# A change to a kernel

A Trainium2 kernel in Tile for eight cores. Each change is traced through the code before it is run; then its result is given, and at the end why.

## The inputs

From the reference program:

~~~python
kernel_name = 'mk_conv_preact_d4_conv_nhwc16_8ad157'
~~~

The reference program's inputs, by name, type and shape, before any split over the cores:

~~~text
x: bfloat16 [4, 32, 32, 16]
L0_conv_M: bfloat16 [32, 32, 1, 32, 32, 1]
L0_conv_W: bfloat16 [32, 32, 1, 32, 32, 1]
L0_conv_G: bfloat16 [32, 32, 3, 3, 16, 16]
L1_conv_M: bfloat16 [32, 32, 1, 32, 32, 1]
L1_conv_W: bfloat16 [32, 32, 1, 32, 32, 1]
L1_conv_G: bfloat16 [32, 32, 3, 3, 16, 16]
L2_conv_W0: bfloat16 [64, 16]
L2_conv_b0: bfloat16 [16]
L2_conv_W1: bfloat16 [80, 16]
L2_conv_b1: bfloat16 [16]
L2_conv_W2: bfloat16 [48, 16]
L2_conv_b2: bfloat16 [16]
L3_conv_M: bfloat16 [32, 32, 1, 32, 32, 1]
L3_conv_Wp: bfloat16 [32, 32, 1, 32, 32, 1]
L3_conv_G: bfloat16 [32, 32, 3, 3, 16, 16]
~~~

## The kernel

This version passes the check below.

~~~python
import numpy as np
import concourse.bass as bass
from concourse import mybir
BF = mybir.dt.bfloat16
F32 = mybir.dt.float32
U32 = mybir.dt.uint32
A = mybir.AluOpType
AF = mybir.ActivationFunctionType
AX = mybir.AxisListType
ALL = [list(range(8))]
def input_shard_spec():
    ax = ("core_a", "core_b", "hbm")
    d = {"x": (None, ax, None, None)}
    for l, names in ((0, "MWG"), (1, "MWG"), (3, ("M", "Wp", "G"))):
        for n in names:
            d[f"L{l}_conv_{n}"] = (ax, None, None, None, None, None)
    return d
def consts():
    p = np.arange(128)
    ident = np.eye(128, dtype=np.float32)
    c = p % 16
    pair = ((c[:, None] // 2) == (c[None, :] // 2)) & ((p[:, None] // 16) == (p[None, :] // 16))
    pair = pair.astype(np.float32) / 2048.0
    return np.concatenate([ident, pair], axis=1)
def consts2():
    p = np.arange(128)
    jb, op = p // 32, (p // 16) % 2
    sgn = np.where(op == 0, 1.0, -1.0)[:, None]
    mA = np.stack([jb == 0, jb == 2], 1)
    mB = np.stack([jb == 1, jb == 3], 1)
    mC = np.stack([jb < 0, jb == 1], 1)
    gi, gh = p // 32, (p // 16) % 2
    gm = (gi[:, None, None] == np.arange(4)[None, :, None]) & (gh[:, None, None] == np.arange(2)[None, None, :])
    rm = jb[:, None] == np.arange(4)[None, :]
    j = 8 * jb[:, None, None] + np.arange(8)[None, None, :]
    m2 = j >= np.arange(32)[None, :, None]
    parts = [sgn, mA, mB, mC, gm.reshape(128, 8), rm, m2.reshape(128, 256), -sgn]
    return np.concatenate([np.asarray(q, np.float32) for q in parts], axis=1)
def rowmasks():
    i, j = np.arange(32)[:, None], np.arange(32)[None, :]
    fill = np.where(j >= i, 3e38, -1e30)
    rst = np.where(j > i, 3e38, -3e38)
    return np.stack([fill, rst], 0).reshape(2, 8, 128).transpose(1, 0, 2).astype(np.float32).copy()
def kernel(tc, ins, outs):
    nc = tc.nc
    out = outs[0]
    LAYERS = [("L0_conv_M", "L0_conv_W", "L0_conv_G"), ("L1_conv_M", "L1_conv_W", "L1_conv_G"), ("L3_conv_M", "L3_conv_Wp", "L3_conv_G")]
    cpool = tc.tile_pool(name="cpool", bufs=1)
    wpool = tc.tile_pool(name="wpool", bufs=2)
    work = tc.tile_pool(name="work", bufs=3)
    dram = tc.tile_pool(name="dram", bufs=2, space=bass.MemoryType.DRAM)
    psum = tc.tile_pool(name="psum", bufs=7, space=bass.MemoryType.PSUM)
    with cpool as cp, wpool as wp, work as wk, psum as pp, tc.tile_pool(name="mpsum", bufs=1, space=bass.MemoryType.PSUM) as mp, dram as dp, tc.manual_schedule():
        serial = [0]
        born = {}
        def live(v):
            assert serial[0] - born[id(v)][0] <= 6, serial[0] - born[id(v)][0]
            return v
        def ps(shape, dt=F32):
            v = ps_(shape, dt)
            serial[0] += 1
            born[id(v)] = (serial[0], v)
            return v
        def ps_(shape, dt):
            n = 1
            for s in shape[1:]:
                n *= s
            t = pp.tile([128, 2048 // mybir.dt.size(dt)], dt, name="blk", tag="blk")
            v = t[: shape[0], :n]
            if len(shape) == 3:
                v = v.rearrange("p (a b) -> p a b", a=shape[1])
            elif len(shape) == 4:
                v = v.rearrange("p (a b c) -> p a b c", a=shape[1], b=shape[2])
            return v
        pid = nc.partition_id()
        misc = mp.tile([128, 512], F32, name="misc")
        cst_np, cst2_np = consts(), consts2()
        rmk_np = rowmasks()
        cst_d = nc.inline_tensor(cst_np)
        cst2_d = nc.inline_tensor(cst2_np)
        rmk_d = nc.inline_tensor(rmk_np)
        cst = cp.tile([128, cst_np.shape[1]], F32, name="cst")
        cst2 = cp.tile([128, cst2_np.shape[1]], F32, name="cst2")
        rmk = cp.tile([128, 2, 128], F32, name="rmk")
        ident, pair = cst[:, 0:128], cst[:, 128:256]
        sgn, mA, mB, mC = cst2[:, 0:1], cst2[:, 1:3], cst2[:, 3:5], cst2[:, 5:7]
        gmask, rmask, mask2, nsgn = cst2[:, 7:15], cst2[:, 15:19], cst2[:, 19:275], cst2[:, 275:276]
        identb = cp.tile([128, 128], BF, name="identb")
        mhalf = cp.tile([128, 1], F32, name="mhalf")
        epst = cp.tile([128, 1], F32, name="epst")
        xr = [cp.tile([128, 8, 16], F32, name=f"xr{b}") for b in range(4)]
        xin = cp.tile([128, 4, 16], BF, name="xin")
        XF = 1160
        X1 = [cp.tile([128, XF], BF, name=f"X1_{b}") for b in range(4)]
        X2 = [cp.tile([128, XF], BF, name=f"X2_{b}") for b in range(4)]
        X0 = [cp.tile([64, XF], BF, name=f"X0_{b}") for b in range(4)]
        send = [cp.tile([64, 4, 34], BF, name=f"send{i}") for i in range(4)]
        inpT = [cp.tile([128, 8, 16], BF, name=f"inpT{b}") for b in range(4)]
        stg = [cp.tile([128, 8, 2], F32, name=f"stg{b}") for b in range(4)]
        g5s = [cp.tile([128, 5, 2048], BF, name=f"g5_{i}") for i in range(2)]
        r4s = [cp.tile([128, 8, 32], F32, name=f"r4_{b}") for b in range(4)]
        rm4s = [cp.tile([128, 33, 8], BF, name=f"rm4_{b}") for b in range(4)]
        wfs = [cp.tile([128, 4, 128], BF, name=f"wf{s}") for s in range(2)]
        mask2b = cp.tile([128, 256], BF, name="mask2b")
        every = [cp.tile([128, 8, 16], BF, name=f"every{b}") for b in range(4)]
        pace = [None]
        def sdma(o, i):
            d = nc.sync.dma_start(o, i)
            if pace[0] is not None:
                tc.add_manual_dep(d.ins, pace[0].ins.name, mybir.DependencyInfo(mybir.DependencyClass.Sync, mybir.DependencyReason.SCHED_ONLY), reason="pace")
        def load_layer(li, res):
            mn, wn, gn = LAYERS[li]
            gt = wp.tile([128, 9, 256], BF, name="gt")
            gsrc = ins[gn][:, :, :, :, :, :].rearrange("h w a b c f -> (h w) (a b) (c f)")
            for k in range(3):
                sdma(gt[:, 3 * k : 3 * k + 3], gsrc[:, 3 * k : 3 * k + 3])
            mt = wp.tile([128, 1024], BF, name="mt")
            wb = wp.tile([128, 1024], BF, name="wb")
            if li:
                yield 2.4
            sdma(mt[:], ins[mn][:, :, :, :, :, :].rearrange("h w a y x d -> (h w) (a y x d)"))
            sdma(wb[:], ins[wn][:, :, :, :, :, :].rearrange("h w a y x d -> (h w) (a y x d)"))
            g5 = g5s[li % 2]
            if li:
                yield 2.4
            gf = gt[:].rearrange("p t x -> p (t x)")
            gtT = wp.tile([128, 18, 128], BF, name="gtT")
            gd = dp.tile([9, 256, 128], BF, name="gd")
            gv = gd[:].rearrange("t (u p) i -> p (t u) i", u=2)
            cen = gf[:, 1024 : 1024 + 272].rearrange("p (c f) -> p c f", f=17)[:, :, 0]
            nc.vector.tensor_scalar(out=cen, in0=cen, scalar1=-1.0, scalar2=None, op0=A.add)
            for g in range(3):
                pm = ps([128, 6, 128], BF)
                for k in range(6):
                    nc.tensor.transpose(pm[:, k, :], gf[:, 128 * (6 * g + k) : 128 * (6 * g + k) + 128], identb[:])
                o = gtT[:, 6 * g : 6 * g + 6, :]
                if g == 1:
                    nc.vector.tensor_copy(o, pm)
                else:
                    nc.scalar.activation(o, pm, AF.Copy)
                sdma(gv[:, 6 * g : 6 * g + 6], o)
                if li:
                    yield 3.2
            for hf in range(2 if li == 0 else 1):
                cs = slice(1024 * hf, 1024 * hf + 1024) if li == 0 else slice(0, 2048)
                n = cs.stop - cs.start
                for p5, h, tap in [(0, 0, 0), (0, 1, 1), (3, 0, 2), (1, 0, 3), (1, 1, 4), (3, 1, 5), (2, 0, 6), (2, 1, 7), (4, 0, 8)]:
                    sdma(g5[h::2, p5, cs], gd[tap].rearrange("(c f) i -> c (f i)", f=16)[:, cs].unsqueeze(0).broadcast_to([4, 16, n]))
                    if li:
                        yield 2.4
                if li == 0:
                    yield 0
            MT = wp.tile([128, 8, 128], BF, name="MT")
            pmt = ps([128, 8, 128], BF)
            for k in range(8):
                nc.tensor.transpose(pmt[:, k, :], mt[:, 128 * k : 128 * k + 128], identb[:])
            nc.scalar.activation(MT[:], live(pmt), AF.Copy)
            res.update(wb=wb, g5=g5, MT=MT)
        L2W = {}
        def load_l2():
            W0, W1, W2 = ins["L2_conv_W0"], ins["L2_conv_W1"], ins["L2_conv_W2"]
            b0, b1, b2 = ins["L2_conv_b0"], ins["L2_conv_b1"], ins["L2_conv_b2"]
            nc.sync.dma_start(cst2[:], cst2_d[:, :])
            nc.sync.dma_start(rmk[:], rmk_d[bass.ds(pid, 1), :, :].broadcast_to([128, 2, 128]))
            stb = cp.tile([128, 7, 16], BF, name="stb")
            for k, src in enumerate([W0[0:32, :], W0[32:64, :], W1[16:48, :], W1[48:80, :], W2[16:48, :]]):
                nc.sync.dma_start(stb[:, k, :], src.unsqueeze(0).broadcast_to([4, 32, 16]))
            for k, src in ((5, W1[0:16, :]), (6, W2[0:16, :])):
                nc.sync.dma_start(stb[:, k, :], src.unsqueeze(0).broadcast_to([8, 16, 16]))
            bb = cp.tile([128, 2], BF, name="bb")
            nc.sync.dma_start(bb[:, 0:1], b0[:].unsqueeze(0).broadcast_to([8, 16]).unsqueeze(2))
            nc.sync.dma_start(bb[:, 1:2], b1[:].unsqueeze(0).broadcast_to([8, 16]).unsqueeze(2))
            b2t = cp.tile([1, 16], BF, name="b2t")
            nc.sync.dma_start(b2t[:], b2[:].unsqueeze(0))
            yield 12.0
            nc.vector.tensor_copy(mask2b[:], mask2)
            ones = cp.tile([1, 128], BF, name="ones")
            nc.vector.memset(ones[:], 1.0)
            for b in range(4):
                nc.vector.memset(rm4s[b][:, 32, :], 0.0)
            bf32 = cp.tile([128, 2], F32, name="bf32")
            nc.vector.tensor_copy(bf32[:], bb[:])
            sg = cp.tile([128, 5, 16], BF, name="sg")
            nc.vector.tensor_scalar(out=sg[:], in0=stb[:, 0:5, :], scalar1=sgn, scalar2=None, op0=A.mult)
            yield 0.8
            def bc(k):
                return sg[:, k, :].unsqueeze(1).unsqueeze(1)
            wr = []
            for s, k in ((0, 1), (1, 3)):
                trip = []
                for n, m in (("A", mA), ("B", mB), ("C", mC)):
                    w = cp.tile([128, 4, 2, 16], BF, name=f"wr{s}{n}")
                    nc.vector.tensor_tensor(out=w[:], in0=bc(k).broadcast_to([128, 4, 2, 16]), in1=m.unsqueeze(1).unsqueeze(3).broadcast_to([128, 4, 2, 16]), op=A.mult)
                    trip.append(w)
                    yield 0.8
                wr.append(trip)
            wf = []
            for s, k in ((0, 0), (1, 2)):
                w = wfs[s]
                for i in range(4):
                    nc.vector.tensor_copy(w[:, i, 32 * i : 32 * i + 32].rearrange("p (a b) -> p a b", a=2), sg[:, k, :].unsqueeze(1).broadcast_to([128, 2, 16]))
                wf.append(w)
                yield 0.8
            wg = []
            gm = gmask.rearrange("p (i n) -> p i n", n=2)
            for n in range(2):
                w = cp.tile([128, 4, 2, 16], BF, name=f"wg{n}")
                nc.vector.tensor_tensor(out=w[:], in0=stb[:, 5, :].unsqueeze(1).unsqueeze(1).broadcast_to([128, 4, 2, 16]), in1=gm[:, :, n].unsqueeze(2).unsqueeze(3).broadcast_to([128, 4, 2, 16]), op=A.mult)
                wg.append(w)
                yield 0.8
            L2W.update(wr=wr, wf=wf, wg=wg, w2a=stb[:, 6, :], w2r=sg[:, 4, :], b=bf32, b2=b2t, ones=ones)
        def bcast(dst_tile, pairs, stream):
            with tc.collective(replica_groups=ALL, shared_outs=[t[:] for t in dst_tile], sems=1, stream=stream) as cc:
                (r,) = cc.sems
                n = 0
                for d, s in pairs:
                    n += cc.remote_dma_broadcast_einops(d, s, remote_sem=r, repeat="R p f -> S p R f")
                cc.wait_inc(r, n, acquire=[t[:] for t in dst_tile])
        def stats(b, res, rows=False):
            T = misc[:, 128 * (b % 2) : 128 * (b % 2) + 128]
            nc.tensor.matmul(T, lhsT=xr[b][:].rearrange("p r c -> p (r c)"), rhs=ident, start=True, stop=True)
            Tr = wk.tile([128, 128], F32, name=f"Tr{b}", bufs=1)
            junk = wk.tile([128, 128], BF, name=f"junks{b}", bufs=1)
            st = wk.tile([128, 2], F32, name=f"st{b}", bufs=1)
            nc.scalar.activation(Tr[:], T, AF.Copy, accum_out=st[:, 0:1])
            nc.scalar.activation(junk[:], T, AF.Square, accum_out=st[:, 1:2])
            if rows:
                s2 = wk.tile([128, 128], F32, name=f"s2{b}", bufs=1)
                nc.vector.scalar_tensor_tensor(out=s2[:], in0=T, scalar=sgn, in1=rmk[:, 0, :], op0=A.mult, op1=A.min)
                s3 = wk.tile([128, 4, 32], F32, name=f"s3{b}", bufs=1)
                nc.vector.tensor_tensor_scan(out=s3[:].rearrange("p i j -> p (i j)"), data0=rmk[:, 1, :], data1=s2[:], initial=-1e30, op0=A.min, op1=A.max)
                s4 = wk.tile([128, 4, 8], F32, name=f"s4{b}", bufs=1)
                for jb in range(4):
                    q = slice(32 * jb, 32 * jb + 32)
                    nc.vector.tensor_copy(s4[q], s3[q, :, 8 * jb : 8 * jb + 8])
                yield 1.2
                bcast([stg[b], r4s[b]], [(stg[b][:], st[:]), (r4s[b][:], s4[:].rearrange("p i j -> p (i j)"))], b % 2)
            else:
                yield 0.8
                bcast([stg[b]], [(stg[b][:], st[:])], b % 2)
            yield RT
            pst = misc[:, 256 + 16 * b : 272 + 16 * b]
            nc.tensor.matmul(pst, lhsT=pair, rhs=stg[b][:].rearrange("p r s -> p (r s)"), start=True, stop=True)
            m = wk.tile([128, 2], F32, name=f"m{b}", bufs=1)
            nc.vector.tensor_reduce(out=m[:], in_=pst.rearrange("p (r s) -> p s r", s=2), op=A.add, axis=AX.X)
            v = wk.tile([128, 1], F32, name=f"v{b}", bufs=1)
            yield 0.4
            nc.vector.scalar_tensor_tensor(out=v[:], in0=m[:, 0:1], scalar=m[:, 0:1], in1=m[:, 1:2], op0=A.mult, op1=A.subtract)
            yield 0.4
            nc.vector.tensor_scalar(out=v[:], in0=v[:], scalar1=0.0, scalar2=-1.0, op0=A.min, op1=A.mult)
            yield 1.2
            rs = wk.tile([128, 1], F32, name=f"rs{b}", bufs=1)
            nc.gpsimd.tensor_tensor(out=v[:], in0=v[:], in1=epst[:], op=A.add)
            nc.gpsimd.tensor_tensor(out=rs[:], in0=v[:], in1=mhalf[:], op=A.pow)
            if rows:
                rf = r4s[b][:].rearrange("p r f -> p (r f)")
                for d in (8, 16, 32, 64, 128):
                    nc.vector.tensor_tensor(out=rf[:, 0 : 256 - d], in0=rf[:, 0 : 256 - d], in1=rf[:, d:256], op=A.max)
                    yield 0.4
            yield POW
            nb = wk.tile([128, 1], F32, name=f"nb{b}", bufs=1)
            nc.vector.scalar_tensor_tensor(out=nb[:], in0=m[:, 0:1], scalar=nsgn if rows else -1.0, in1=rs[:], op0=A.mult, op1=A.mult)
            res.update(Tr=Tr, rs=rs, nb=nb)
        def exchange(b):
            res = {}
            yield from stats(b, res)
            Tr, rs, nb = res["Tr"], res["rs"], res["nb"]
            sb = send[b]
            yield 0.4
            nc.scalar.activation(sb[:, :, 1:33], Tr[0:64, :].rearrange("p (y x) -> p y x", y=4), AF.Identity, bias=nb[0:64, :], scale=rs[0:64, :])
            yield D2P
            pT = misc[:, 320 + 16 * b : 336 + 16 * b]
            for y in range(4):
                nc.tensor.matmul(pT[32 * y : 32 * y + 32, :], lhsT=sb[0:16, y, 1:33], rhs=identb[0:16, 0:16], start=True, stop=True, tile_position=(0, 32 * y))
            mT = wk.tile([128, 16], BF, name=f"mT{b}", bufs=1)
            nc.vector.tensor_copy(mT[:], pT)
            yield 0.8
            sbf = sb[:].rearrange("p y x -> p (y x)")
            bcast([X0[b], inpT[b]], [(X0[b][:, 34 : 34 + 1088].rearrange("p (R f) -> p R f", R=8), sbf), (inpT[b][:], mT[:])], b % 2)
            src = X0[b][:, 34 : 34 + 1088]
            for d in (X1[b][0::2, 34 : 34 + 1088], X1[b][1::2, 33 : 33 + 1088], X2[b][0::2, 34 : 34 + 1088], X2[b][1::2, 0:1088]):
                nc.sync.dma_start(d, src)
            yield XARR
        def l2(b):
            res = {}
            yield from stats(b, res, True)
            rs, nb = res["rs"], res["nb"]
            rb = wk.tile([128, 256], BF, name=f"rb{b}", bufs=1)
            yield 0.4
            nc.scalar.activation(rb[:], r4s[b][:].rearrange("p r f -> p (r f)"), AF.Identity, bias=nb[:], scale=rs[:])
            yield 0.8
            rm = rm4s[b]
            nc.vector.tensor_tensor(out=rm[:, 0:32, :].rearrange("p i j -> p (i j)"), in0=rb[:], in1=mask2b[:], op=A.mult)
            yield 0.4
            F2 = wk.tile([128, 4, 4, 8], BF, name=f"F2{b}", bufs=1)
            nc.vector.tensor_tensor(out=F2[:], in0=rm[:, bass.ds(pid * 4, 4), :].unsqueeze(2).broadcast_to([128, 4, 4, 8]), in1=rmask.unsqueeze(1).unsqueeze(3).broadcast_to([128, 4, 4, 8]), op=A.mult)
            yield D2P
            def dp_mm(s, g):
                Ps = [ps([128, 512]) for _ in range(2)]
                Wa, Wb_, Wc = L2W["wr"][s]
                for n in range(2):
                    pv = Ps[n][:, 0:289].rearrange("p (k j) -> p k j", j=17)
                    ks = slice(16 * n, 16 * n + 17)
                    def fl(w):
                        return w[:].rearrange("p a b c -> p (a b c)")
                    nc.tensor.matmul(pv[:, :, 1:9], lhsT=fl(Wa), rhs=rm[:, ks, :], start=True, stop=False)
                    nc.tensor.matmul(pv[:, :, 9:17], lhsT=fl(Wb_), rhs=rm[:, ks, :], start=False, stop=False)
                    nc.tensor.matmul(pv[:, :, 0:1], lhsT=fl(Wc), rhs=rm[:, ks, 7:8], start=False, stop=False)
                    i0, k0 = (0, 1) if n == 0 else (15, 0)
                    kn = 17 - k0
                    for i in range(4):
                        nc.tensor.matmul(
                            pv[:, k0:17, :], lhsT=L2W["wf"][s][:, i, :],
                            rhs=F2[:, i].rearrange("p a b -> p (a b)")[:, i0 : i0 + kn].unsqueeze(2).broadcast_to([128, kn, 17]),
                            start=False, stop=(g is None and i == 3),
                        )
                    if g is not None:
                        nc.tensor.matmul(pv, lhsT=fl(L2W["wg"][n]), rhs=g[:].unsqueeze(2).broadcast_to([128, 17, 17]), start=False, stop=True)
                return Ps
            g = None
            for s in range(2):
                P = dp_mm(s, g)
                yield 0.8
                gm2 = wk.tile([128, 2, 17], F32, name=f"gm2{b}", bufs=1)
                for n in range(2):
                    nc.vector.tensor_reduce(out=gm2[:, n, :], in_=live(P[n])[:, 0:289].rearrange("p (k j) -> p j k", j=17), op=A.max, axis=AX.X)
                gm = wk.tile([128, 17], F32, name=f"gm{b}", bufs=1)
                nc.vector.tensor_tensor(out=gm[:], in0=gm2[:, 0, :], in1=gm2[:, 1, :], op=A.max)
                yield 0.8
                g = wk.tile([128, 17], BF, name=f"g{b}", bufs=1)
                nc.scalar.activation(g[:], gm[:], AF.Sigmoid, bias=L2W["b"][:, s : s + 1])
                yield 1.6
            F1 = wk.tile([128, 4, 2, 16], BF, name=f"F1{b}", bufs=1)
            nc.vector.tensor_tensor(out=F1[:], in0=g[:, 1:17].unsqueeze(1).unsqueeze(1).broadcast_to([128, 4, 2, 16]), in1=gmask.rearrange("p (i n) -> p i n", n=2).unsqueeze(3).broadcast_to([128, 4, 2, 16]), op=A.mult)
            yield 0.8
            yield 0.8
            po = misc[:, 384 + 16 * b : 400 + 16 * b]
            nc.tensor.matmul(po, lhsT=F1[:].rearrange("p a b c -> p (a b c)"), rhs=L2W["w2a"], start=True, stop=False)
            nc.tensor.matmul(po, lhsT=F2[:].rearrange("p a b c -> p (a b c)"), rhs=L2W["w2r"], start=False, stop=False)
            nc.tensor.matmul(po, lhsT=L2W["ones"][:], rhs=L2W["b2"][:], start=False, stop=True)
            so = wk.tile([128, 16], F32, name=f"so{b}", bufs=1)
            nc.scalar.activation(so[:], po, AF.Sigmoid)
            yield 0.8
            nc.vector.tensor_tensor(out=xr[b][:], in0=xr[b][:], in1=so[:].unsqueeze(1).broadcast_to([128, 8, 16]), op=A.add)
        def final(b):
            mine = wk.tile([128, 16], BF, name=f"mine{b}", bufs=1)
            nc.vector.tensor_copy(mine[:], xr[b][:, 0, :])
            bcast([every[b]], [(every[b][:], mine[:])], b % 2)
            yield 0.8
            nc.sync.dma_start(out[b].rearrange("(r h) w c -> (h w) r c", r=8), every[b][:])
        D2P, RT, POW, FIN, XARR, STEP = 2.2, 4.2, 2.2, 1.6, 5.0, 0.42
        chains = []
        now = [0.0]
        def run_ready():
            for c in sorted(chains, key=lambda c: c[2]):
                if c[2] <= now[0] + 1e-9:
                    d = next(c[0], "end")
                    if d == "end":
                        chains.remove(c)
                    else:
                        c[2] = now[0] + d
        def add(gen, key, delay=0.0):
            chains.append([gen, key, now[0] + delay])
        def tick():
            now[0] += STEP
            run_ready()
        def drain(key):
            if any(c[1] == key for c in chains):
                flush(0)
            while any(c[1] == key for c in chains):
                now[0] = max(now[0], min(c[2] for c in chains))
                run_ready()
        def finish_conv(li, b, acc, lw):
            while any(q[1] is acc for q in pend):
                yield 0.4
            yield FIN
            po = misc[:, 384 + 16 * b : 400 + 16 * b]
            for r in range(8):
                nc.tensor.matmul(po, lhsT=lw["MT"][:, r, :], rhs=inpT[b][:, r, :], start=(r == 0), stop=(r == 7))
            am = wk.tile([128, 16], F32, name=f"am{b}", bufs=1)
            nc.vector.tensor_tensor(out=am[:], in0=acc[:, 1, :], in1=po, op=A.add)
            yield 0.4
            nc.vector.tensor_tensor(out=am[:], in0=am[:], in1=acc[:, 0, :], op=A.add)
            yield 0.4
            nc.vector.tensor_tensor(out=xr[b][:], in0=xr[b][:], in1=am[:].unsqueeze(1).broadcast_to([128, 8, 16]), op=A.add)
            yield D2P
            if li == 1:
                yield from l2(b)
                yield D2P
            if li < 2:
                yield from exchange(b)
            else:
                yield from final(b)
        pend = []
        def flush(keep):
            while len(pend) > keep:
                pr, acc, t, q = pend.pop(0)
                ja = wk.tile([128, 1024], BF, name="ja", bufs=3)
                o = 1 if q.start else 0
                nc.scalar.activation(ja[:, q], pr[:, q], AF.Copy, scale=-1.0, accum_out=acc[:, o, t : t + 1])
        SKEW = [0, 1, 2, 4]
        ORDER = [(0, 0), (0, 1), (0, 2), (1, 0), (0, 3), (1, 1), (1, 2), (1, 3), (2, 0), (2, 1), (2, 2), (2, 3)]
        units = [(li, b, u) for li, b in ORDER for u in range(8)]
        banks, rls, accs = {}, {}, {}
        def emit(U, r, s):
            li, b, u = units[U]
            lw = lws[li]
            t, half = 2 * u + r % 2, r // 2
            if s == 0:
                banks[U, r] = ps([128, 512])
                if u == 0 and r == 0:
                    accs[li, b] = wk.tile([128, 2, 16], F32, name=f"acc{b}", bufs=2)
                    nc.gpsimd.memset(accs[li, b][:, 1, :], 0.0)
            acc = accs[li, b]
            sec = X2[b] if s == 3 else X1[b]
            off = half * 16 * 34 + (34 * s if s < 3 else 2 if s == 3 else 2 * 34 + 2)
            rhs = sec[32 * r : 32 * r + 32, off : off + 544].rearrange("p (y x) -> p y x", x=34)[:, :, 0:32]
            bank = banks[U, r]
            nc.tensor.matmul(bank, lhsT=lw["g5"][32 * r : 32 * r + 32, s, 128 * t : 128 * t + 128], rhs=rhs, start=(s == 0), stop=(s == 4), tile_position=(32 * r, 0))
            if s < 4:
                return
            del banks[U, r]
            wb = lw["wb"][:, 512 * half : 512 * half + 512]
            if r % 2 == 0 or (u % 2 == 0 and half == 0):
                jd = wk.tile([128, 512], BF, name="jd", bufs=6)
                nc.vector.scalar_tensor_tensor(out=jd[:], in0=bank, scalar=0.0, in1=wb, op0=A.min, op1=A.mult, accum_out=acc[:, half, t : t + 1])
            else:
                full = u % 2 == 1
                if not full or half == 0:
                    rls[U] = wk.tile([128, 1024], BF, name="rl", bufs=4)
                rl = rls[U]
                pace[0] = nc.scalar.activation(rl[:, 512 * half : 512 * half + 512], bank, AF.Relu, scale=-1.0)
                if half == 1:
                    del rls[U]
                    q = slice(0 if full else 512, 1024)
                    pr = wk.tile([128, 1024], BF, name="pr", bufs=4)
                    nc.gpsimd.tensor_tensor(out=pr[:, q], in0=rl[:, q], in1=lw["wb"][:, q], op=A.mult)
                    flush(2)
                    pend.append((pr, acc, t, q))
            if u == 7 and r == 3:
                add(finish_conv(li, b, acc, lw), ("E", li + 1, b), 0.1)
        def run_units():
            tail = None
            for U, (li, b, u) in enumerate(units):
                if u == 0:
                    busy = any(c[1] in (("E", li, b), ("W", li)) for c in chains) or (li == 0 and b == 3)
                    if busy and tail is not None:
                        for k in range(5, 5 + SKEW[3]):
                            for r in range(4):
                                if 0 <= k - SKEW[r] <= 4:
                                    emit(tail, r, k - SKEW[r])
                            tick()
                        tail = None
                    drain(("W", li))
                    drain(("E", li, b))
                    if (li, b) in ((0, 0), (1, 1)):
                        add(load_layer(li + 1, lws[li + 1]), ("W", li + 1))
                    if b == 1 and li == 0:
                        add(load_l2(), ("W2",))
                    if li == 0 and b == 3:
                        drain(("W2",))
                for k in range(5):
                    for r in range(4):
                        pp_ = k - SKEW[r]
                        if pp_ >= 0:
                            emit(U, r, pp_)
                        elif tail is not None:
                            emit(tail, r, pp_ + 5)
                    tick()
                tail = U
            for k in range(5, 5 + SKEW[3]):
                for r in range(4):
                    if 0 <= k - SKEW[r] <= 4:
                        emit(tail, r, k - SKEW[r])
                tick()
        nc.scalar.dma_start(xin[:], ins["x"][:, :, :, :].rearrange("b h w c -> (h w) b c"))
        nc.sync.dma_start(cst[:], cst_d[:, :])
        nc.gpsimd.memset(mhalf[:], -0.5)
        nc.gpsimd.memset(epst[:], 1e-5)
        for b in range(4):
            nc.gpsimd.memset(send[b][:], 0.0)
        nc.vector.tensor_copy(identb[:], ident)
        for b in range(4):
            nc.vector.tensor_copy(xr[b][:], xin[:, b, :].unsqueeze(1).broadcast_to([128, 8, 16]))
        lws = [{}, {}, {}]
        for w in wfs:
            nc.gpsimd.memset(w[:].bitcast(U32), 0)
        e0 = exchange(0)
        next(e0)
        next(e0)
        for i in range(2):
            nc.gpsimd.memset(g5s[i][:, 4, :].bitcast(U32), 0)
        l0 = load_layer(0, lws[0])
        next(l0)
        for b in range(4):
            nc.gpsimd.memset(X1[b][:].bitcast(U32), 0)
            if b == 0:
                nc.gpsimd.memset(X2[b][:].bitcast(U32), 0)
            else:
                nc.vector.memset(X2[b][:].bitcast(U32), 0)
        add(e0, ("E", 0, 0), 0.1)
        for b in range(1, 4):
            add(exchange(b), ("E", 0, b), 3.0 + b)
        drain(("E", 0, 0))
        add(l0, ("W", 0))
        drain(("W", 0))
        run_units()
        while chains:
            drain(chains[0][1])
~~~

## The check

Each version is built for the chip and then run in the instruction-level simulator with its race detector on. The run must end, and the outputs must be finite and agree with the reference within bounds. A version can fail by a data race, a semaphore race, a deadlock, NaN or inf, wrong values, a read of memory that it has not written, or a refusal by the build. The simulator fills memory that was never written with NaN and refuses most reads of bytes that still belong to an earlier tile. Tile gives a tile its slot at its first write; tiles of one tag take their slots in the order in which the code first writes them, while other ready work may be reordered; a deadlock over slots is found when the kernel is built.

## Change 1, to the kernel above

~~~diff
--- before.py
+++ after.py
@@ -18,10 +18,8 @@
 def consts():
     p = np.arange(128)
     ident = np.eye(128, dtype=np.float32)
-    c = p % 16
-    pair = ((c[:, None] // 2) == (c[None, :] // 2)) & ((p[:, None] // 16) == (p[None, :] // 16))
-    pair = pair.astype(np.float32) / 2048.0
-    return np.concatenate([ident, pair], axis=1)
+    gsel = ((p[:, None] % 16) // 2 == np.arange(8)[None, :]).astype(np.float32)
+    return np.concatenate([ident, gsel], axis=1)
 def consts2():
     p = np.arange(128)
     jb, op = p // 32, (p // 16) % 2
@@ -82,13 +80,16 @@
         cst = cp.tile([128, cst_np.shape[1]], F32, name="cst")
         cst2 = cp.tile([128, cst2_np.shape[1]], F32, name="cst2")
         rmk = cp.tile([128, 2, 128], F32, name="rmk")
-        ident, pair = cst[:, 0:128], cst[:, 128:256]
+        ident, gsel = cst[:, 0:128], cst[:, 128:136]
         sgn, mA, mB, mC = cst2[:, 0:1], cst2[:, 1:3], cst2[:, 3:5], cst2[:, 5:7]
         gmask, rmask, mask2, nsgn = cst2[:, 7:15], cst2[:, 15:19], cst2[:, 19:275], cst2[:, 275:276]
         identb = cp.tile([128, 128], BF, name="identb")
-        mhalf = cp.tile([128, 1], F32, name="mhalf")
-        epst = cp.tile([128, 1], F32, name="epst")
-        xr = [cp.tile([128, 8, 16], F32, name=f"xr{b}") for b in range(4)]
+        mhalf = cp.tile([128, 9], F32, name="mhalf")
+        invn = cp.tile([128, 128], F32, name="invn")
+        xr = [cp.tile([128, 16], F32, name=f"xr{b}") for b in range(4)]
+        sq = [cp.tile([128, 16], F32, name=f"sq{b}") for b in range(4)]
+        xrep = [cp.tile([128, 8, 16], F32, name=f"xrep{b}") for b in range(4)]
+        ps2 = [cp.tile([128, 2, 8], F32, name=f"ps2{b}") for b in range(4)]
         xin = cp.tile([128, 4, 16], BF, name="xin")
         XF = 1160
         X1 = [cp.tile([128, XF], BF, name=f"X1_{b}") for b in range(4)]
@@ -96,7 +97,7 @@
         X0 = [cp.tile([64, XF], BF, name=f"X0_{b}") for b in range(4)]
         send = [cp.tile([64, 4, 34], BF, name=f"send{i}") for i in range(4)]
         inpT = [cp.tile([128, 8, 16], BF, name=f"inpT{b}") for b in range(4)]
-        stg = [cp.tile([128, 8, 2], F32, name=f"stg{b}") for b in range(4)]
+        stg = [cp.tile([128, 8, 16], F32, name=f"stg{b}") for b in range(4)]
         g5s = [cp.tile([128, 5, 2048], BF, name=f"g5_{i}") for i in range(2)]
         r4s = [cp.tile([128, 8, 32], F32, name=f"r4_{b}") for b in range(4)]
         rm4s = [cp.tile([128, 33, 8], BF, name=f"rm4_{b}") for b in range(4)]
@@ -218,12 +219,20 @@
                 cc.wait_inc(r, n, acquire=[t[:] for t in dst_tile])
         def stats(b, res, rows=False):
             T = misc[:, 128 * (b % 2) : 128 * (b % 2) + 128]
-            nc.tensor.matmul(T, lhsT=xr[b][:].rearrange("p r c -> p (r c)"), rhs=ident, start=True, stop=True)
+            q2 = ps2[b]
+            nc.vector.tensor_tensor(out=sq[b][:], in0=xr[b][:], in1=xr[b][:], op=A.mult)
+            nc.vector.tensor_reduce(out=q2[:, 0, :], in_=xr[b][:].rearrange("p (g q) -> p g q", q=2), op=A.add, axis=AX.X)
+            nc.vector.tensor_reduce(out=q2[:, 1, :], in_=sq[b][:].rearrange("p (g q) -> p g q", q=2), op=A.add, axis=AX.X)
+            nc.vector.tensor_copy(xrep[b][:], xr[b][:].unsqueeze(1).broadcast_to([128, 8, 16]))
+            yield D2P
+            pst = misc[:, 256 + 16 * b : 272 + 16 * b]
+            nc.tensor.matmul(pst, lhsT=invn[:], rhs=q2[:].rearrange("p s g -> p (s g)"), start=True, stop=True)
+            nc.tensor.matmul(T, lhsT=xrep[b][:].rearrange("p r c -> p (r c)"), rhs=ident, start=True, stop=True)
             Tr = wk.tile([128, 128], F32, name=f"Tr{b}", bufs=1)
-            junk = wk.tile([128, 128], BF, name=f"junks{b}", bufs=1)
-            st = wk.tile([128, 2], F32, name=f"st{b}", bufs=1)
-            nc.scalar.activation(Tr[:], T, AF.Copy, accum_out=st[:, 0:1])
-            nc.scalar.activation(junk[:], T, AF.Square, accum_out=st[:, 1:2])
+            st = wk.tile([128, 16], F32, name=f"st{b}", bufs=1)
+            nc.scalar.activation(st[:], pst, AF.Copy)
+            if not rows:
+                nc.scalar.activation(Tr[:], T, AF.Copy)
             if rows:
                 s2 = wk.tile([128, 128], F32, name=f"s2{b}", bufs=1)
                 nc.vector.scalar_tensor_tensor(out=s2[:], in0=T, scalar=sgn, in1=rmk[:, 0, :], op0=A.mult, op1=A.min)
@@ -239,41 +248,43 @@
                 yield 0.8
                 bcast([stg[b]], [(stg[b][:], st[:])], b % 2)
             yield RT
-            pst = misc[:, 256 + 16 * b : 272 + 16 * b]
-            nc.tensor.matmul(pst, lhsT=pair, rhs=stg[b][:].rearrange("p r s -> p (r s)"), start=True, stop=True)
-            m = wk.tile([128, 2], F32, name=f"m{b}", bufs=1)
-            nc.vector.tensor_reduce(out=m[:], in_=pst.rearrange("p (r s) -> p s r", s=2), op=A.add, axis=AX.X)
-            v = wk.tile([128, 1], F32, name=f"v{b}", bufs=1)
-            yield 0.4
-            nc.vector.scalar_tensor_tensor(out=v[:], in0=m[:, 0:1], scalar=m[:, 0:1], in1=m[:, 1:2], op0=A.mult, op1=A.subtract)
-            yield 0.4
-            nc.vector.tensor_scalar(out=v[:], in0=v[:], scalar1=0.0, scalar2=-1.0, op0=A.min, op1=A.mult)
-            yield 1.2
-            rs = wk.tile([128, 1], F32, name=f"rs{b}", bufs=1)
-            nc.gpsimd.tensor_tensor(out=v[:], in0=v[:], in1=epst[:], op=A.add)
+            m = wk.tile([128, 2, 9], F32, name=f"m{b}", bufs=1)
+            nc.vector.tensor_reduce(out=m[:, :, 1:9], in_=stg[b][:].rearrange("p r (s g) -> p s g r", s=2), op=A.add, axis=AX.X)
+            v = wk.tile([128, 9], F32, name=f"v{b}", bufs=1)
+            yield 0.4
+            jp = wk.tile([128, 2, 8], F32, name=f"jp{b}", bufs=1)
+            for k in range(2):
+                nc.vector.scalar_tensor_tensor(out=jp[:, k, :], in0=m[:, k, 1:9], scalar=1.0, in1=gsel, op0=A.mult, op1=A.mult, accum_out=m[:, k, 0:1])
+            yield 0.4
+            nc.vector.tensor_tensor(out=v[:], in0=m[:, 0, :], in1=m[:, 0, :], op=A.mult)
+            yield 0.4
+            nc.vector.tensor_tensor(out=v[:], in0=m[:, 1, :], in1=v[:], op=A.subtract)
+            yield 0.4
+            nc.vector.tensor_scalar(out=v[:], in0=v[:], scalar1=0.0, scalar2=1e-5, op0=A.max, op1=A.add)
+            yield 0.8
+            rs = wk.tile([128, 9], F32, name=f"rs{b}", bufs=1)
             nc.gpsimd.tensor_tensor(out=rs[:], in0=v[:], in1=mhalf[:], op=A.pow)
             if rows:
                 rf = r4s[b][:].rearrange("p r f -> p (r f)")
                 for d in (8, 16, 32, 64, 128):
                     nc.vector.tensor_tensor(out=rf[:, 0 : 256 - d], in0=rf[:, 0 : 256 - d], in1=rf[:, d:256], op=A.max)
                     yield 0.4
+            else:
+                d = wk.tile([128, 16], F32, name=f"d{b}", bufs=1)
+                nc.vector.tensor_tensor(out=d[:].rearrange("p (g q) -> p g q", q=2), in0=xr[b][:].rearrange("p (g q) -> p g q", q=2), in1=m[:, 0, 1:9].unsqueeze(2).broadcast_to([128, 8, 2]), op=A.subtract)
+                res["d"] = d
             yield POW
             nb = wk.tile([128, 1], F32, name=f"nb{b}", bufs=1)
-            nc.vector.scalar_tensor_tensor(out=nb[:], in0=m[:, 0:1], scalar=nsgn if rows else -1.0, in1=rs[:], op0=A.mult, op1=A.mult)
+            nc.vector.scalar_tensor_tensor(out=nb[:], in0=m[:, 0, 0:1], scalar=nsgn if rows else -1.0, in1=rs[:, 0:1], op0=A.mult, op1=A.mult)
             res.update(Tr=Tr, rs=rs, nb=nb)
         def exchange(b):
             res = {}
             yield from stats(b, res)
             Tr, rs, nb = res["Tr"], res["rs"], res["nb"]
             sb = send[b]
-            yield 0.4
-            nc.scalar.activation(sb[:, :, 1:33], Tr[0:64, :].rearrange("p (y x) -> p y x", y=4), AF.Identity, bias=nb[0:64, :], scale=rs[0:64, :])
-            yield D2P
-            pT = misc[:, 320 + 16 * b : 336 + 16 * b]
-            for y in range(4):
-                nc.tensor.matmul(pT[32 * y : 32 * y + 32, :], lhsT=sb[0:16, y, 1:33], rhs=identb[0:16, 0:16], start=True, stop=True, tile_position=(0, 32 * y))
             mT = wk.tile([128, 16], BF, name=f"mT{b}", bufs=1)
-            nc.vector.tensor_copy(mT[:], pT)
+            nc.vector.tensor_tensor(out=mT[:].rearrange("p (g q) -> p g q", q=2), in0=res["d"][:].rearrange("p (g q) -> p g q", q=2), in1=rs[:, 1:9].unsqueeze(2).broadcast_to([128, 8, 2]), op=A.mult)
+            nc.scalar.activation(sb[:, :, 1:33], Tr[0:64, :].rearrange("p (y x) -> p y x", y=4), AF.Identity, bias=nb[0:64, :], scale=rs[0:64, 0:1])
             yield 0.8
             sbf = sb[:].rearrange("p y x -> p (y x)")
             bcast([X0[b], inpT[b]], [(X0[b][:, 34 : 34 + 1088].rearrange("p (R f) -> p R f", R=8), sbf), (inpT[b][:], mT[:])], b % 2)
@@ -287,7 +298,7 @@
             rs, nb = res["rs"], res["nb"]
             rb = wk.tile([128, 256], BF, name=f"rb{b}", bufs=1)
             yield 0.4
-            nc.scalar.activation(rb[:], r4s[b][:].rearrange("p r f -> p (r f)"), AF.Identity, bias=nb[:], scale=rs[:])
+            nc.scalar.activation(rb[:], r4s[b][:].rearrange("p r f -> p (r f)"), AF.Identity, bias=nb[:], scale=rs[:, 0:1])
             yield 0.8
             rm = rm4s[b]
             nc.vector.tensor_tensor(out=rm[:, 0:32, :].rearrange("p i j -> p (i j)"), in0=rb[:], in1=mask2b[:], op=A.mult)
@@ -341,10 +352,10 @@
             so = wk.tile([128, 16], F32, name=f"so{b}", bufs=1)
             nc.scalar.activation(so[:], po, AF.Sigmoid)
             yield 0.8
-            nc.vector.tensor_tensor(out=xr[b][:], in0=xr[b][:], in1=so[:].unsqueeze(1).broadcast_to([128, 8, 16]), op=A.add)
+            nc.vector.tensor_tensor(out=xr[b][:], in0=xr[b][:], in1=so[:], op=A.add)
         def final(b):
             mine = wk.tile([128, 16], BF, name=f"mine{b}", bufs=1)
-            nc.vector.tensor_copy(mine[:], xr[b][:, 0, :])
+            nc.vector.tensor_copy(mine[:], xr[b][:])
             bcast([every[b]], [(every[b][:], mine[:])], b % 2)
             yield 0.8
             nc.sync.dma_start(out[b].rearrange("(r h) w c -> (h w) r c", r=8), every[b][:])
@@ -371,22 +382,16 @@
                 now[0] = max(now[0], min(c[2] for c in chains))
                 run_ready()
         def finish_conv(li, b, acc, lw):
+            yield 0.4
+            nc.vector.tensor_tensor(out=xr[b][:], in0=xr[b][:], in1=acc[:, 0, :], op=A.add)
             while any(q[1] is acc for q in pend):
                 yield 0.4
             yield FIN
-            po = misc[:, 384 + 16 * b : 400 + 16 * b]
-            for r in range(8):
-                nc.tensor.matmul(po, lhsT=lw["MT"][:, r, :], rhs=inpT[b][:, r, :], start=(r == 0), stop=(r == 7))
-            am = wk.tile([128, 16], F32, name=f"am{b}", bufs=1)
-            nc.vector.tensor_tensor(out=am[:], in0=acc[:, 1, :], in1=po, op=A.add)
-            yield 0.4
-            nc.vector.tensor_tensor(out=am[:], in0=am[:], in1=acc[:, 0, :], op=A.add)
-            yield 0.4
-            nc.vector.tensor_tensor(out=xr[b][:], in0=xr[b][:], in1=am[:].unsqueeze(1).broadcast_to([128, 8, 16]), op=A.add)
-            yield D2P
+            nc.vector.tensor_tensor(out=xr[b][:], in0=xr[b][:], in1=acc[:, 1, :], op=A.add)
+            yield 0.4
             if li == 1:
                 yield from l2(b)
-                yield D2P
+                yield 0.4
             if li < 2:
                 yield from exchange(b)
             else:
@@ -412,6 +417,13 @@
                     accs[li, b] = wk.tile([128, 2, 16], F32, name=f"acc{b}", bufs=2)
                     nc.gpsimd.memset(accs[li, b][:, 1, :], 0.0)
             acc = accs[li, b]
+            if s == 0 and r == 0 and u in (5, 6):
+                po = misc[:, 384 + 16 * b : 400 + 16 * b]
+                if u == 5:
+                    for q in range(8):
+                        nc.tensor.matmul(po, lhsT=lw["MT"][:, q, :], rhs=inpT[b][:, q, :], start=(q == 0), stop=(q == 7))
+                else:
+                    nc.vector.tensor_tensor(out=xr[b][:], in0=xr[b][:], in1=po, op=A.add)
             sec = X2[b] if s == 3 else X1[b]
             off = half * 16 * 34 + (34 * s if s < 3 else 2 if s == 3 else 2 * 34 + 2)
             rhs = sec[32 * r : 32 * r + 32, off : off + 544].rearrange("p (y x) -> p y x", x=34)[:, :, 0:32]
@@ -476,16 +488,17 @@
         nc.scalar.dma_start(xin[:], ins["x"][:, :, :, :].rearrange("b h w c -> (h w) b c"))
         nc.sync.dma_start(cst[:], cst_d[:, :])
         nc.gpsimd.memset(mhalf[:], -0.5)
-        nc.gpsimd.memset(epst[:], 1e-5)
+        nc.gpsimd.memset(invn[:], 1.0 / 2048.0)
         for b in range(4):
             nc.gpsimd.memset(send[b][:], 0.0)
         nc.vector.tensor_copy(identb[:], ident)
         for b in range(4):
-            nc.vector.tensor_copy(xr[b][:], xin[:, b, :].unsqueeze(1).broadcast_to([128, 8, 16]))
+            nc.vector.tensor_copy(xr[b][:], xin[:, b, :])
         lws = [{}, {}, {}]
         for w in wfs:
             nc.gpsimd.memset(w[:].bitcast(U32), 0)
         e0 = exchange(0)
+        next(e0)
         next(e0)
         next(e0)
         for i in range(2):
~~~

### Trace

**Step 1. The hunks, in order.**
- `consts()`: `pair` becomes `gsel` [128,8]; `cst` shrinks to 136 columns.
- Tiles: `mhalf` [128,9], new `invn` [128,128], `xr` now [128,16], new `sq`, `xrep`, `ps2`, `stg` [128,8,16]; `epst` goes.
- `stats` front: pair sums on VectorE, a matmul into `pst` (misc columns 256+16b), then the T matmul from `xrep`; `st` is [128,16]; `Tr` is written only without rows.
- `stats` back: reduction over `stg`, `gsel` selection with `accum_out`, [128,9] variance and `rs`, new `d`.
- `exchange`: `mT` comes from `d` and `rs`, and the four PE transposes go.
- `l2`, `final`: the indices of `rs` and `xr`.
- `finish_conv`: `acc[:, 0, :]` is added before the `pend` loop, `acc[:, 1, :]` after it.
- `emit`: the `po` matmuls at u=5 and their add to `xr` at u=6.
- Start: `invn` memset, `xr` copy, a third `next(e0)`.

**Step 2. Constants and statistics.** Does the mean survive? `q2` holds 8 pair sums and 8 pair square sums per position. The matmul by `invn` gives on every partition the sum over 128 positions divided by 2048. `tensor_reduce` of `stg` over r adds 8 cores, and 8·128·2 = 2048. `m[:, :, 1:9]` holds the groups; `m[:, k, 0:1]` is the accumulated product with `gsel`, where partition p picks group (p%16)//2, matching T's (r c) partitions. The variance is m1 − m0², clamped at 0, plus 1e-5, the old value with signs rearranged. The arithmetic holds.

**Step 3. New operands.** `pst` and T are read from PSUM by ScalarE and VectorE only. `xr + po` has one PSUM input. The GpSimd `pow` works on SBUF. `invn` is memset before `exchange(0)` begins. All columns of `m` are written before `v` reads them: 1:9 by the reduce, 0 by the two `accum_out`. These are legal and written first.

**Step 4. The bank of `misc`.** `misc` is 128×512 F32, one 2 KiB bank. The Trainium skill's PSUM page says that a first matmul clears written-bits over the whole bank in its quadrants, so an interleaved group would lose its sum. The `po` group at u=5 is eight matmuls issued in one Python loop with no yield; TensorE matmuls complete in program order, so no other group's start falls inside. `pst` and T are single matmuls, and clearing bits leaves data. `po` is read at u=6, and b's l2 group on those columns comes only after `finish_conv`. No loss there.

**Step 5. `po` inputs and `Tr`.** `lw["MT"]` exists because `drain(("W", li))` runs at u=0, and `inpT[b]` because `drain(("E", li, b))` does. With rows, `Tr` is created but never written; `l2` takes only `rs` and `nb`. Nothing reads it.

**Step 6. `stg` under a fast peer.** Could a peer's next broadcast land while `stg[b]` is still read? The tile is in `shared_outs`, and the local reduce is a tracked access. How the collective signals readiness is not in the printed lines.

**Step 7. The third `next(e0)`.** The yields are now D2P, 0.8, then the broadcast and RT. Three calls reach RT, where two did before. Consistent.

**Step 8. The early add in `finish_conv`.** The new lines are `yield 0.4`, then `in1=acc[:, 0, :]`, and only then `while any(q[1] is acc for q in pend)`. Who writes `acc[:, 0, t]`?
- VectorE writes half 0 where `r % 2 == 0 or (u % 2 == 0 and half == 0)`. That covers all even t, and odd t for even u.
- For odd u, r=1 takes the else branch and only fills `rl`. At r=3 `full` is true, q is 0:1024, and `pend.append((pr, acc, t, q))` follows. The write comes in `flush` with `o = 1 if q.start else 0`, so o = 0: column t = 2u+1 of half 0.

So `acc[:, 0, 3]`, `7`, `11` and `15` are written only by `flush`. The memset covers only `acc[:, 1, :]`.

**Step 9. `pend` by hand for (0,0).** Each unit calls `flush(2)` and then appends one entry. u=0 gives [0]; u=2 gives [0,1,2]; u=3 pops 0 and leaves [1,2,3]; u=7 leaves [5,6,7]. Entry 5 owes `acc[:, 0, 11]`, entry 6 `acc[:, 1, 13]`, and entry 7 `acc[:, 0, 15]`. Right after that append, `add(finish_conv(...), ..., 0.1)` runs.

**Step 10. Does something flush before the add?** `drain` calls `flush(0)`, but only if a chain with its key is alive. The question is whether E(0,1) is alive when (0,1) begins.
- e0, past three yields, still needs about 0.1 + 1.6 + 0.8 + 2.2 + 0.8 + 5.0 = 10.5.
- `exchange(1)` starts at 4.0 and takes 2.2+0.8+4.2+1.6+0.8+2.2+0.8+5.0 = 17.6, ending near 21.6.
- The gap is about 11.1; rounding of each remaining yield to 0.42 ticks adds at most about 3.
- Layer 0's W yields are 0. The (0,0) units take 8·5·0.42 = 16.8.

So E(0,1) has ended, W 0 has ended, `busy` is false, and neither drain flushes.

**Step 11. The trips at the start of (0,1).** With SKEW[3]=4, r=3, s=4 of (0,0) u=7 is emitted at k=3 of the next unit. Its tick runs `finish_conv` to `yield 0.4`. The tick of k=4, 0.42 later, issues the add over all 16 columns of `acc[:, 0, :]`. Unit (0,1) u=0 reaches its own `flush(2)` only one unit later, and entry 7 is popped two units after that. The add therefore precedes the writes of columns 11 and 15 in the code's own order. Tile orders a later write after this read; it cannot move the write ahead. The old code read `acc[:, 0, :]` only after the `pend` loop emptied.

**Step 12. What those columns hold.** `acc0` is in its first slot, and nothing has written columns 11 and 15 of half 0. They are NaN fill. A later layer's acc in a reused slot would expose an earlier tile's bytes there.

**Step 13. Weighing.** The front arithmetic, bank use and operands hold. The readiness of `stg` is left open, as in step 6. The early add over `acc[:, 0, :]` reads two columns whose ScalarE writes are still queued in `pend`; the Python order fixes this, so it happens on every schedule, at the first convolution's finish. The first fault to be expected is a read of never-written memory; if the fill is only noticed downstream, NaN in `xr[0]` is the same fault.

Verdict before the run: it reads memory that it has not written, or goes out of bounds (chance of passing: 4 in 100).

### Result

The version read memory that it had not written, or went out of bounds.

~~~text
concourse.bass_interp.WorkerFailure: Worker process crashed during simulation: 2 (exit code 1), 3 (exit code 1), 4 (exit code 1), 5 (exit code 1), 6 (exit code 1), 7 (exit code 1), 8 (exit code 1)
Worker 2 raised RuntimeError: Attempt to read data for sbuf tensor acc0_366 (id: 90) accessed memory that's partially uninitialized
(The other workers' errors are in this exception's `raised`, and on stderr.)
~~~

## Trying a fix

Steps 8 to 12 already found this fault. The tile `acc0_366` that worker 2 reads is the first `acc0`; "partially uninitialized" fits columns 11 and 15 of `acc[:, 0, :]`, still owed by `pend` when `finish_conv` adds them. The add has to follow the `pend` loop.

~~~diff
--- before.py
+++ after.py
@@ -384,7 +384,7 @@
         def finish_conv(li, b, acc, lw):
             yield 0.4
-            nc.vector.tensor_tensor(out=xr[b][:], in0=xr[b][:], in1=acc[:, 0, :], op=A.add)
             while any(q[1] is acc for q in pend):
                 yield 0.4
+            nc.vector.tensor_tensor(out=xr[b][:], in0=xr[b][:], in1=acc[:, 0, :], op=A.add)
             yield FIN
             nc.vector.tensor_tensor(out=xr[b][:], in0=xr[b][:], in1=acc[:, 1, :], op=A.add)
~~~

When the loop ends, every `flush` write to this `acc` has been issued, so all 16 columns of half 0 are written before the add, and Tile makes the add wait for them. No tile, space or yield is added, and the yields keep their order. The remaining risk is a fault that the crash hid, in the later `l2` or the repeated `stg` broadcasts; the traced arithmetic and bank use speak against one. Chance of passing: 88 in 100.

The patched version passed the check.

The pass confirms that waiting for `pend` removes the read of unwritten columns, and the `l2` and `stg` faults that the forecast feared did not appear; the patched version was not run on a chip. The patch cures the fault. It gives up only the early place of the half-0 add, while the `po` add at u=6 stays early. No other printed read of `acc` needs mending. The passing run tests the change's other hunks together, none of them alone.

## Why change 1 failed

Tile's rule decides the case: it orders accesses to a tile as the code writes them, so a read written ahead of its producer is never made to wait for it. Before the change, `while any(q[1] is acc for q in pend)` stood ahead of both reads of `acc`.

A chip (not run) would be harmed: by the code the add takes stale SBUF bytes and loses the sums flushed later.

The trace in hindsight. Steps 8 to 11 decided it and hold: the half-0 columns owed by `flush`, the three entries left in `pend`, no drain in between, and the add one tick after the generator's first run. The sums 10.5, 17.6, 21.6 and 16.8 stand when recounted.

Step 6, and its mention in step 13, left open how the collective signals `stg` readiness. The patched version keeps that broadcast, so the detector did not object to it; the chip is not settled. The pass also agrees with steps 2 to 5 and 7.

To carry over. When a read of an accumulator is moved ahead of a loop that waits for a deferred-work list such as `pend`, list which columns only that list's flush writes and count the entries still queued at the new place.
